# A change to a kernel

A Trainium2 kernel in raw Bass. Each change is traced through the code before it is run; then its result is given, and at the end why.

## The inputs

From the reference program:

~~~python
kernel_name = 'mk_recurrent_d2_jaxref_r8_86f47e'
~~~

The reference program's inputs, by name, type and shape:

~~~text
L0_attn_x: float32 [1, 2048, 128]
L0_attn_Wk: float32 [64, 128]
L0_attn_Wv: float32 [64, 128]
L0_attn_Wq: float32 [64, 128]
L0_attn_fast_alpha: float32 []
L0_attn_slow_alpha: float32 []
L0_attn_nm_w1: float32 [128, 64]
L0_attn_nm_b1: float32 [128]
L0_attn_nm_w2: float32 [64, 128]
L0_attn_nm_b2: float32 [64]
L0_attn_ir_w1: float32 [64, 128]
L0_attn_ir_b1: float32 [64]
L0_attn_ir_w2: float32 [1, 64]
L0_attn_ir_b2: float32 [1]
L0_attn_pw: float32 [3, 128]
L0_attn_Wo: float32 [128, 64]
L0_attn_norm_w: float32 [64]
L0_ffn_w1: float32 [8, 128, 352]
L0_ffn_w3: float32 [8, 128, 352]
L0_ffn_w2: float32 [8, 352, 128]
L1_attn_Wq: float32 [128, 128]
L1_attn_bq: float32 [128]
L1_attn_Wk: float32 [128, 128]
L1_attn_bk: float32 [128]
L1_attn_Wv: float32 [128, 128]
L1_attn_bv: float32 [128]
L1_attn_Wo: float32 [128, 128]
L1_attn_bo: float32 [128]
L1_attn_rel_bias: float32 [32, 16]
L1_attn_W1: float32 [128, 128]
L1_attn_b1: float32 [128]
L1_attn_W2: float32 [128, 128]
L1_attn_b2: float32 [128]
L1_ffn_w_up: float32 [512, 128]
L1_ffn_w_down: float32 [128, 512]
~~~

## The kernel

This version passes the check below. Parts that the changes do not touch are left out, as marked.

~~~python
import math
from contextlib import ExitStack
import concourse.bass as bass
from concourse import mybir
F32 = mybir.dt.float32
BF16 = mybir.dt.bfloat16
ALU = mybir.AluOpType
ACT = mybir.ActivationFunctionType
AX = mybir.AxisListType
P = 128
D = 128
DS = 64
T = 2048
NT = T // P
GT = 4
NG = NT // GT
GW = GT * P
FF = 352
FCH = [(0, 128), (128, 128), (256, 96)]
EPG = 2
ET = GT // EPG
KQV = 3 * DS + 3
LEVELS = 7
SURPRISE = float(math.log(0.7 / 0.3) * (1.0 + 1e-6))
NC = 16
DH = 8
# ... lines 27 to 31 left out
class Steps:
    def __init__(self, sem, names):
        self.sem, self.names, self.next = sem, names, 0
    def credit(self):
        return len(self.names)
    def now(self, name, turn):
        return (turn + 1) * len(self.names) + (self.names.index(name) + 1)
    def before(self, name, turn):
        return turn * len(self.names) + (self.names.index(name) + 1)
    def ends(self, name):
        assert self.names[self.next] == name, (name, self.names[self.next])
        self.next += 1
        return self.sem, 1
def hold(engine, held, sem, value):
    engine.wait_ge(sem, value)
    engine.sem_inc(held, 1)
def memory_and_ffn_phase(nc, ctx, sb, sem, banks, c, w, keep, state, nlast, x_dram, w1_dram, w3_dram, w2_dram):
    R4 = range(GT)
    xg = sb("xg", [P, GT, D], F32)
    stats = sb("stats", [P, GT, 6], F32)
    mv = sb("mv", [P, GT, 2], F32)
    rstd = sb("rstd", [P, GT], F32)
    xn = sb("xn", [P, GT, D], F32)
    xnT = sb("xnT", [P, GW], F32)
    kqv = sb("kqv", [P, GT, KQV], F32)
    sq = sb("sq", [P, GT, 2, DS], F32)
    ss = sb("ss", [P, GT, 2], F32)
    rn = sb("rn", [P, GT, 2], F32)
    kqn = sb("kqn", [P, GT, 2, DS], F32)
    qkp = sb("qkp", [P, GT, DS], F32)
    qk = sb("qk", [P, GT], F32)
    fm = sb("fm", [P, GW], F32)
    nmh = sb("nmh", [P, GW], F32)
    nuT = sb("nuT", [DS, GW], F32)
    uslow = sb("uslow", [P, GT], F32)
    pmax = sb("pmax", [P, GT], F32)
    psh = sb("psh", [P, GT, 3], F32)
    pex = sb("pex", [P, GT, 3], F32)
    psum_ = sb("psum_", [P, GT], F32)
    prec = sb("prec", [P, GT], F32)
    path = sb("path", [P, GT, 3], F32)
    w1e = sb("w1e", [P, EPG, FF], F32)
    w3e = sb("w3e", [P, EPG, FF], F32)
    w2e = sb("w2e", [P, EPG, len(FCH), D], F32)
    hsil = sb("hsil", [P, 2, ET * P], F32)
    hT = sb("hT", [P, EPG, len(FCH), ET * P], F32)
    gsil = sb("gsil", [P, GT, D], F32)
# ... lines 79 to 91 stand in the diff
    dsq = sb("dsq", [P, GT, DS], F32)
    err = sb("err", [P, GT], F32)
    uneu = sb("uneu", [P, GT], F32)
    udiag = sb("udiag", [P, GT, P], F32)
    na = sb("na", [DS, GW], F32)
    nb = sb("nb", [DS, GW], F32)
    nst = sb("nst", [DS, GW], F32)
    coef = sb("coef", [P, GT, 5], F32)
    ctmp = sb("ctmp", [P, GT, 2], F32)
    srcc = sb("srcc", [P, GT, 5, DS], F32)
    o = sb("o", [P, GT, DS], F32)
    osq = sb("osq", [P, GT, DS], F32)
    oss = sb("oss", [P, GT], F32)
    orn = sb("orn", [P, GT], F32)
    on = sb("on", [P, GT, DS], F32)
    oT = sb("oT", [DS, GW], F32)
    sg = sb("sg", [P, GT, D], F32)
    x1 = sb("x1", [P, GT, D], F32)
    xn1 = sb("xn1", [P, GT, D], F32)
    xn1T = sb("xn1T", [P, GW], F32)
    qkf = sb("qkf", [P, 2, GW], F32)
    r1 = sb("r1", [P, 2, GW], F32)
    qkparts = sb("qkparts", [P, 2, 3, GW], BF16)
    x_loaded = sem("x_loaded")
    parts_stored = sem("parts_stored")
# ... lines 117 to 141 stand in the diff
    block = ctx.enter_context(nc.Block())
    @block.sync
    def _(sp):
        sp.sem_inc(parts_stored, 64)
        with sp.Fori(0, NG) as g:
            sp.wait_ge(dve_s.sem, dve_was("x1", g))
            sp.dma_start(xg[:], x_dram[bass.ds(g * GT, GT)].rearrange("t p d -> p t d")).then_inc(x_loaded, 16)
            for e in range(EPG):
                sp.wait_ge(pe_s.sem, pe_was("down", g))
                sp.dma_start(w1e[:, e, :], w1_dram[bass.ds(g * EPG + e, 1)].rearrange("e p f -> p (e f)")).then_inc(w_loaded[e], 16)
                sp.dma_start(w3e[:, e, :], w3_dram[bass.ds(g * EPG + e, 1)].rearrange("e p f -> p (e f)")).then_inc(w_loaded[e], 16)
                sp.dma_start(w2e[:, e, 0:2, :], w2_dram[bass.ds(g * EPG + e, 1), 0:256, :]
                             .rearrange("e (c p) d -> p (e c) d", p=P)).then_inc(w_loaded[e], 16)
                sp.dma_start(w2e[0:96, e, 2, :], w2_dram[bass.ds(g * EPG + e, 1), 256:352, :]
                             .rearrange("e p d -> p (e d)")).then_inc(w_loaded[e], 16)
            sp.wait_ge(pool_s.sem, pool_at("lo", g))
# ... lines 158 to 162 left out
    def _(pe):
        mm, tr = nc.tensor.matmul, nc.tensor.transpose
        ident = c["ident"]
        pe.sem_inc(pe_s.sem, pe_s.credit())
        with pe.Fori(0, NG) as g:
            pe.wait_ge(dve_s.sem, dve_at("xn", g))
            for i in R4:
                ins = tr(b[0][:, i * P:(i + 1) * P], xn[:, i, :], ident[:])
            ins.then_inc(*pe_s.ends("xT"))
            pe.wait_ge(dve_s.sem, dve_at("xT", g))
            mm(b[6][:], w["fm"][:], xnT[:], start=True, stop=True).then_inc(*pe_s.ends("fm"))
            for h in range(2):
                for i in range(2):
                    n = 2 * h + i
                    ins = mm(b[1 + h][:, i * 256:i * 256 + KQV], xnT[:, n * P:(n + 1) * P], w["kqv"][:],
                             start=True, stop=True)
                ins.then_inc(*pe_s.ends(f"kqv{h}"))
            pe.wait_ge(act_s.sem, act_at("vT", g))
            mm(b[7][:], w["nm1"][:], fm[0:DS, :], start=True, stop=True).then_inc(*pe_s.ends("nmh"))
            pe.wait_ge(act_s.sem, act_at("hir", g))
            for i in R4:
                ins = mm(b[4][:, i:i + 1], fm[DS:P, i * P:(i + 1) * P], w["ir2"][DS:P, :], start=True, stop=True)
# ... lines 185 to 265 stand in the diff
            ins.then_inc(*pe_s.ends("ubc"))
            hold(pe, held, dve_s.sem, dve_at("nst", g))
            for i in R4:
                ins = tr(b[7][:, i * DS:(i + 1) * DS], nst[:, i * P:(i + 1) * P], ident[0:DS, 0:DS])
            ins.then_inc(*pe_s.ends("nsT"))
            hold(pe, held, dve_s.sem, dve_at("on", g))
            for i in R4:
                ins = tr(b[6][0:DS, i * P:(i + 1) * P], on[:, i, :], ident[:])
            ins.then_inc(*pe_s.ends("oT"))
            pe.wait_ge(act_s.sem, act_at("oT", g))
            for i in R4:
                ins = mm(b[7][:, i * P:(i + 1) * P], oT[:, i * P:(i + 1) * P], w["wo"][:], start=True, stop=True)
            ins.then_inc(*pe_s.ends("out"))
            pe.wait_ge(dve_s.sem, dve_at("xn1", g))
            for i in R4:
                ins = tr(b[0][:, i * P:(i + 1) * P], xn1[:, i, :], ident[:])
            ins.then_inc(*pe_s.ends("x1T"))
            pe.wait_ge(dve_s.sem, dve_at("x1T", g))
# ... lines 284 to 290 left out
    def _(dve):
        v = nc.vector
        dve.sem_inc(dve_s.sem, dve_s.credit())
        with dve.Fori(0, NG) as g:
            def own(name):
                dve.wait_ge(dve_s.sem, dve_at(name, g))
            dve.wait_ge(x_loaded, g * 16 + 16)
            for i in R4:
                ins = v.bn_stats(stats[:, i, :], xg[:, i, :])
            ins.then_inc(*dve_s.ends("stats"))
            hold(dve, held, dve_s.sem, dve_at("stats", g))
            for i in R4:
                ins = v.bn_aggr(mv[:, i, :], stats[:, i, :])
            ins.then_inc(*dve_s.ends("mv"))
            dve.wait_ge(pool_s.sem, pool_at("rstd", g))
            for i in R4:
                ins = v.tensor_scalar(xn[:, i, :], xg[:, i, :], mv[:, i, 0:1], rstd[:, i:i + 1], ALU.subtract, ALU.mult)
            ins.then_inc(*dve_s.ends("xn"))
            dve.wait_ge(pe_s.sem, pe_at("xT", g))
            v.tensor_copy(xnT[:], b[0][:]).then_inc(*dve_s.ends("xT"))
            for h in range(2):
                dve.wait_ge(pe_s.sem, pe_at(f"kqv{h}", g))
                v.tensor_copy(kqv[:, 2 * h:2 * h + 2, :], b[1 + h][:].rearrange("p (t f) -> p t f", t=2)[:, :, 0:KQV]).then_inc(*dve_s.ends(f"kqv{h}"))
            dve.wait_ge(pool_s.sem, pool_at("sq", g))
            v.tensor_reduce(ss[:], sq[:], AX.X, ALU.add).then_inc(*dve_s.ends("ss"))
            dve.wait_ge(pool_s.sem, pool_at("rn", g))
# ... lines 317 to 358 stand in the diff
            v.scalar_tensor_tensor(dif[:], psm[:], -0.5, kqv[:, :, 2 * DS:3 * DS], ALU.mult, ALU.add).then_inc(*dve_s.ends("dif"))
            dve.wait_ge(pool_s.sem, pool_at("dsq", g))
            v.tensor_reduce(err[:], dsq[:], AX.X, ALU.add).then_inc(*dve_s.ends("err"))
            own("err")
            v.tensor_scalar(uneu[:], err[:], SURPRISE, None, ALU.is_gt).then_inc(*dve_s.ends("uneu"))
            own("uneu")
            for i in R4:
                ins = v.tensor_scalar(udiag[:, i, :], c["ident"][:], uneu[:, i:i + 1], None, ALU.mult)
            ins.then_inc(*dve_s.ends("udiag"))
            dve.wait_ge(pe_s.sem, pe_at("ubc", g))
            v.tensor_scalar(na[:], b[6][0:DS, :], -0.1, 1.0, ALU.mult, ALU.add).then_inc(*dve_s.ends("na"))
            v.scalar_tensor_tensor(nb[:], b[6][0:DS, :], 0.1, nuT[:], ALU.mult, ALU.mult).then_inc(*dve_s.ends("nb"))
            own("nb")
            v.tensor_tensor_scan(nst[:], na[:], nb[:], nlast[:, 0:1], ALU.mult, ALU.add).then_inc(*dve_s.ends("nst"))
            own("nst")
            v.tensor_copy(nlast[:], nst[:, GW - 1:GW]).then_inc(*dve_s.ends("nlast"))
            dve.wait_ge(pool_s.sem, pool_at("srcc", g))
            v.tensor_reduce(o[:], srcc[:].rearrange("p t s d -> p t d s"), AX.X, ALU.add).then_inc(*dve_s.ends("o"))
            dve.wait_ge(pool_s.sem, pool_at("osq", g))
            v.tensor_reduce(oss[:], osq[:], AX.X, ALU.add).then_inc(*dve_s.ends("oss"))
            dve.wait_ge(pool_s.sem, pool_at("orn", g))
# ... lines 380 to 392 left out
            dve.wait_ge(pool_s.sem, pool_at("rstd1", g))
            v.tensor_copy(keep["x1"][:, bass.ds(g * GT, GT), :], x1[:])
            for i in R4:
                ins = v.tensor_scalar(xn1[:, i, :], x1[:, i, :], mv[:, i, 0:1], rstd[:, i:i + 1], ALU.subtract, ALU.mult)
            ins.then_inc(*dve_s.ends("xn1"))
            dve.wait_ge(pe_s.sem, pe_at("x1T", g))
            v.tensor_copy(xn1T[:], b[0][:]).then_inc(*dve_s.ends("x1T"))
            own("x1T")
            v.tensor_copy(keep["xn1"][:, bass.ds(g * GT, GT), :], xn1[:])
            dve.wait_ge(pe_s.sem, pe_at("v", g))
            v.tensor_tensor(keep["v"][:, bass.ds(g * (GT * NC), GT * NC), :].rearrange("p (t c) d -> p t (c d)", t=GT), b[4][:].rearrange("p (t d) -> p t d", d=D),
                            w["bv_row"][:].unsqueeze(1).broadcast_to((P, GT, D)), ALU.add).then_inc(*dve_s.ends("v"))
    @block.scalar
    def _(act):
        a = nc.scalar.activation
        act.sem_inc(act_s.sem, act_s.credit())
        with act.Fori(0, NG) as g:
            act.wait_ge(pe_s.sem, pe_at("fm", g))
            nc.scalar.copy(fm[0:DS, :], b[6][0:DS, :]).then_inc(*act_s.ends("vT"))
            a(fm[DS:P, :], b[6][DS:P, :], ACT.Gelu, bias=w["irb1"][DS:P, :]).then_inc(*act_s.ends("hir"))
            act.wait_ge(pe_s.sem, pe_at("nmh", g))
# ... lines 414 to 439 stand in the diff
            nc.scalar.mul(oT[:], b[6][0:DS, :], w["normw"][:, 0:1]).then_inc(*act_s.ends("oT"))
            for n, name in enumerate("qk"):
                act.wait_ge(pe_s.sem, pe_at(name, g))
                if n == 0:
                    act.wait_ge(pool_s.sem, pool_was("lo", g))
                a(qkf[:, n, :], b[1 + n][:], ACT.Identity, bias=w["l1b"][:, n:n + 1]).then_inc(*act_s.ends(name))
            act.wait_ge(pe_s.sem, pe_at("vT", g))
            a(keep["vT"][:, bass.ds(g * GW, GW)], b[3][:], ACT.Identity, bias=w["l1b"][:, 2:3]).then_inc(*act_s.ends("vT1"))
    @block.gpsimd
    def _(pool):
        p_ = nc.gpsimd
        pool.sem_inc(pool_s.sem, pool_s.credit())
        with pool.Fori(0, NG) as g:
            def own(name):
                hold(pool, held, pool_s.sem, pool_at(name, g))
            def power(name, out, in_, n):
                p_.tensor_tensor(out, in_, c["mhalf"][:, 0:n], ALU.pow).then_inc(*pool_s.ends(name))
            hold(pool, held, dve_s.sem, dve_at("mv", g))
            p_.tensor_scalar(rstd[:], mv[:, :, 1], 1e-5, None, ALU.add).then_inc(*pool_s.ends("ve"))
            own("ve")
            power("rstd", rstd[:], rstd[:], GT)
            hold(pool, held, dve_s.sem, dve_at("kqv1", g))
            kq = kqv[:, :, 0:2 * DS]
            p_.tensor_tensor(sq[:].rearrange("p t s d -> p t (s d)"), kq, kq, ALU.mult).then_inc(*pool_s.ends("sq"))
            hold(pool, held, dve_s.sem, dve_at("ss", g))
            p_.tensor_scalar(rn[:], ss[:], 1e-24, None, ALU.max).then_inc(*pool_s.ends("nc"))
            own("nc")
# ... lines 467 to 489 stand in the diff
            p_.tensor_tensor(ctmp[:, :, 0], path[:, :, 0], qk[:], ALU.mult)
            p_.tensor_tensor(ctmp[:, :, 1], path[:, :, 1], qk[:], ALU.mult).then_inc(*pool_s.ends("c0"))
            own("c0")
            p_.tensor_scalar(coef[:, :, 2], ctmp[:, :, 0], c["be"][:, 0:1], None, ALU.mult)
# ... lines 494 to 499 stand in the diff
                             coef[:].rearrange("p t s -> p (t s)").unsqueeze(2).broadcast_to((P, GT * 5, DS)), ALU.mult).then_inc(*pool_s.ends("srcc"))
            hold(pool, held, dve_s.sem, dve_at("o", g))
            p_.tensor_tensor(osq[:], o[:], o[:], ALU.mult).then_inc(*pool_s.ends("osq"))
            hold(pool, held, dve_s.sem, dve_at("oss", g))
            p_.tensor_scalar(orn[:], oss[:], 1.0 / DS, 1e-6, ALU.mult, ALU.add).then_inc(*pool_s.ends("ov"))
            own("ov")
            power("orn", orn[:], orn[:], GT)
            hold(pool, held, dve_s.sem, dve_at("mv1", g))
            p_.tensor_scalar(rstd[:], mv[:, :, 1], 1e-5, None, ALU.add).then_inc(*pool_s.ends("ve1"))
            own("ve1")
            power("rstd1", rstd[:], rstd[:], GT)
            hold(pool, held, act_s.sem, act_at("k", g))
            hold(pool, held, parts_stored, g * 64 + 64)
            parts = [qkparts[:, :, j, :] for j in range(3)]
            p_.tensor_copy(parts[0], qkf[:]).then_inc(*pool_s.ends("hi"))
            own("hi")
            p_.tensor_tensor(r1[:], qkf[:], parts[0], ALU.subtract).then_inc(*pool_s.ends("r1"))
# ... lines 517 to 522 left out
def attention_phase(nc, ctx, sb, sem, ps, c, keep):
    PAIRS = [(a, b) for a in range(3) for b in range(3)]
# ... lines 525 to 556 left out
    held, ready = sem("held"), sem("ones_set")
# ... lines 558 to 596 left out
    pe_s = Steps(sem("pe_b"), sum((pe_names(j) for j in JR), []))
    dve_s = Steps(sem("dve_b"), sum((dve_names(j) for j in JR), []))
    act_s = Steps(sem("act_b"), sum((act_names(j) for j in JR), []))
    pool_s = Steps(sem("pool_b"), [f"vh{j}" for j in JR])
# ... lines 601 to 607 left out
    def load_head(sp, n, j):
        for r, pair in enumerate(PAIRS):
            for side, buf in ((0, qb[j]), (1, kb[j])):
                src = keep["parts"][bass.ds(n, 1), side, pair[side]].rearrange("n (c d) t -> d (n c) t", d=DH)
# ... lines 612 to 618 left out
    def _(sp):
# ... lines 620 to 638 left out
    def _(pe):
        mm = nc.tensor.matmul
# ... lines 641 to 645 left out
            return nc.tensor.transpose(ps[0:NC, OB, 0:P], nmx[:], c["ident"][:])
# ... lines 647 to 687 left out
                        ins = nc.tensor.transpose(ps[:, OB + half, t * P:(t + 1) * P], oq[:, half, t * P:(t + 1) * P], c["ident"][:])
# ... lines 689 to 709 left out
    def _(act):
# ... lines 711 to 726 left out
    def _(dve):
# ... lines 728 to 795 left out
    def _(pool):
# ... lines 797 to 806 left out
def output_phase(nc, ctx, sb, sem, banks, c, w, keep, x_out, d):
    R4 = range(GT)
# ... lines 809 to 846 left out
    stats = sb("stats", [P, GT, 6], F32)
    mv = sb("mv", [P, GT, 2], F32)
    rstd = sb("rstd", [P, GT], F32)
    ab = sb("ab", [P, GT, D], F32)
    abT = sb("abT", [P, GW], F32)
    hT = sb("h2T", [P, GW], F32)
# ... lines 853 to 855 left out
    loaded, placed, once, tabled, bias_loaded, out_stored, held = (sem(x) for x in (
        "loaded", "placed", "once", "tabled", "bias_loaded", "out_stored", "held"))
    pe_s = Steps(sem("pe_c"), ["xT"] + [f"up{k}" for k in range(NF)] + ["ss", "down"] + [f"att{i}" for i in R4]
                 + ["wo", "abT", "h", "ff"])
    dve_s = Steps(sem("dve_c"), ["pad", "scan", "suf", "attc", "ssx", "rx", "xq", "xqT", "ss", "rd", "y", "y1", "stats", "mv",
                                 "ab", "abT", "y2", "y3", "stats2", "mv2", "s2", "sg", "res"])
    act_s = Steps(sem("act_c"), [f"g{k}" for k in range(NF)] + ["gate", "attT", "h"])
    pool_s = Steps(sem("pool_c"), ["xsq", "rx0", "rx1", "xb", "tm0"] + ["tm1"] + [f"gsq{k}" for k in range(NF)]
                   + ["rd0", "rd1", "tm2", "tm3", "rstd", "rstd2"])
# ... lines 865 to 870 left out
    def _(sp):
# ... lines 872 to 885 left out
    def _(pe):
        mm, tr = nc.tensor.matmul, nc.tensor.transpose
        ident = c["ident"]
# ... lines 889 to 942 left out
    def _(dve):
        v = nc.vector
        n = [0]
        def chain(ins):
            n[0] += 1
            ins.then_inc(tabled, 1)
            dve.wait_ge(tabled, n[0])
# ... lines 950 to 970 left out
        with dve.Fori(0, NG) as g:
            def own(name):
                dve.wait_ge(dve_s.sem, dve_s.now(name, g))
# ... lines 974 to 977 left out
                hold(dve, held, dve_s.sem, dve_s.now("stats" + suffix, g))
# ... lines 979 to 981 left out
                dve.wait_ge(pool_s.sem, pool_s.now("rstd" + suffix, g))
# ... lines 983 to 987 left out
            v.tensor_copy(vpad[:, :, FAR - 1:FAR - 1 + P], keep["vT"][:, bass.ds(g * GW, GW)].rearrange("p (t f) -> p t f", t=GT)).then_inc(*dve_s.ends("pad"))
# ... lines 989 to 1003 left out
            dve.wait_ge(pe_s.sem, pe_s.now("xT", g))
            v.tensor_copy(xqT[:], b[0][:]).then_inc(*dve_s.ends("xqT"))
            dve.wait_ge(pe_s.sem, pe_s.now("ss", g))
            v.tensor_copy(ssd[:], b[0][:, 0:4 * GT].rearrange("p (t a) -> p t a", a=4)[:, :, 0]).then_inc(*dve_s.ends("ss"))
# ... lines 1008 to 1030 left out
    def _(act):
# ... lines 1032 to 1037 left out
            act.wait_ge(pe_s.sem, pe_s.now("down", g))
# ... lines 1039 to 1047 left out
    def _(pool):
        p_ = nc.gpsimd
# ... lines 1050 to 1053 left out
        with pool.Fori(0, NG) as g:
            def own(name):
                hold(pool, held, pool_s.sem, pool_s.now(name, g))
# ... lines 1057 to 1078 left out
            hold(pool, held, dve_s.sem, dve_s.now("ss", g))
# ... lines 1080 to 1082 left out
            hold(pool, held, dve_s.sem, dve_s.now("mv", g))
# ... lines 1084 to 1097 left out
def constants_phase(nc, ctx, sb, sem, c, w, keep, state, nlast, d):
# ... lines 1099 to 1113 left out
    def _(sp):
# ... lines 1115 to 1117 left out
    def _(pool):
# ... lines 1119 to 1121 left out
    def _(dve):
        v = nc.vector
        n = [0]
        def chain(ins):
            n[0] += 1
            ins.then_inc(table_step, 1)
            dve.wait_ge(table_step, n[0])
# ... lines 1129 to 1133 left out
            chain(v.tensor_scalar(c["arow"][:, s, :], c["ones"][:], c["al"][:, s:s + 1], None, ALU.mult))
            chain(v.memset(pw[:, s, 0:1], 1.0))
            chain(v.tensor_tensor_scan(pw[:, s, 1:P + 1], c["arow"][:, s, :], scratch[:], 1.0, ALU.mult, ALU.add))
            chain(v.tensor_tensor_scan(toep[:, s, :], c["arow"][:, s, :], c["ident"][:], 0.0, ALU.mult, ALU.add))
            chain(v.tensor_scalar(c["kdc"][:, s:s + 1], toep[:, s, P - 1:P], c["be"][:, s:s + 1], None, ALU.mult))
            chain(v.tensor_tensor_reduce(scratch[:], pw[:, s, 0:P], c["ident"][:], -1.0, 0.0, ALU.mult, ALU.add, c["nega"][:, s:s + 1]))
            chain(v.memset(scratch[:], 0.0))
            chain(v.tensor_copy(c["aend"][:, s:s + 1], pw[:, s, P:P + 1]))
            chain(v.tensor_copy(c["arow"][:, s, :], pw[:, s, 0:P]))
            chain(v.memset(c["decay"][:, s, P:P + 1], 0.0))
            chain(v.tensor_scalar(c["decay"][:, s, P + 1:2 * P], toep[:, s, 0:P - 1], c["be"][:, s:s + 1], None, ALU.mult))
            chain(v.tensor_scalar(c["decay"][:, s, 0:P], c["decay"][:, s, P:2 * P], -1.0, None, ALU.mult))
        chain(v.memset(nlast[:], 0.0))
        chain(v.memset(state[:], 0.0))
def build(nc, d, out):
    with ExitStack() as whole:
# ... lines 1150 to 1152 left out
        sb, sem = allocators(whole)
        ps = whole.enter_context(nc.psum_tensor("ps", [P, 8, 512], F32))
        banks = [ps[:, i, :] for i in range(8)]
        keep = dict(x1=sb("x1_all", [P, NT, D], F32), xn1=sb("xn1_all", [P, NT, D], F32),
                    v=sb("v_all", [P, NT * NC, DH], F32), vT=sb("vT_all", [P, T], F32),
                    parts=nc.dram_tensor("qk_parts", (NT + 2, 2, 3, P, P), BF16).ap(), max_row=nc.dram_tensor("max_row", (3, T), BF16).ap(),
# ... lines 1159 to 1164 left out
        c = dict(ident=sb("ident", [P, P], F32), ones=sb("ones", [P, P], F32), al=sb("al", [P, 2], F32),
                 be=sb("be", [P, 2], F32), decay=sb("decay", [P, 2, 2 * P], F32), nega=sb("nega", [P, 2], F32),
                 kdc=sb("kdc", [P, 2], F32), arow=sb("arow", [P, 2, P], F32), aend=sb("aend", [P, 2], F32),
                 mhalf=sb("mhalf", [P, 8], F32))
        state = sb("state", [DS, 2, DS], F32)
# ... lines 1170 to 1179 left out
def kernel(**inputs):
# ... lines 1181 to 1186 left out
    arrays = {
# ... lines 1188 to 1200 left out
        "dim_mask": np.tile(np.eye(DH, dtype=np.float32), (NC, 1)),
# ... lines 1202 to 1209 left out
~~~

## The check

Each version is built for the chip and then run in the instruction-level simulator with its race detector on. The run must end, and the outputs must be finite and agree with the reference within bounds. A version can fail by a data race, a semaphore race, a deadlock, NaN or inf, wrong values, a read of memory that it has not written, or a refusal by the build. The simulator fills memory that was never written with NaN and refuses most reads of bytes that still belong to an earlier tile.

## Change 1, to the kernel above

~~~diff
--- before.py
+++ after.py
@@ -79,13 +79,13 @@
     x0 = sb("x0", [P, GT, 2, 2, DS], F32)
     kd = sb("kd", [P, GT, 2, DS], F32)
     kdt = sb("kdt", [P, GT, DS], F32)
-    kqT = sb("kqT", [DS, 2, P], F32)
-    aqT = sb("aqT", [DS, 2, P], F32)
-    np_ = sb("np_", [P, 2, 2, P], F32)
-    nt0 = sb("nt0", [P, 2, P], F32)
-    lv = sb("lv", [P, 2, 4, P], F32)
-    xs = sb("xs", [P, 2, 2, 2, DS], F32)
-    yT = sb("yT", [DS, 2, P], F32)
+    kqT = sb("kqT", [DS, GT, 2, P], F32)
+    aqT = sb("aqT", [DS, GT, 2, P], F32)
+    np_ = sb("np_", [P, GT, 2, 2, P], F32)
+    nt0 = sb("nt0", [P, 2, 2, P], F32)
+    lv = sb("lv", [P, 2, 2, 4, P], F32)
+    xs = sb("xs", [P, GT, 2, 2, 2, DS], F32)
+    yT = sb("yT", [DS, GT, 2, P], F32)
     src = sb("src", [P, GT, 5, DS], F32)
     psm = sb("psm", [P, GT, DS], F32)
     dif = sb("dif", [P, GT, DS], F32)
@@ -117,25 +117,44 @@
     held = sem("held")
     w_loaded = [sem("w_loaded0"), sem("w_loaded1")]
     FE = [(e, k) for e in range(EPG) for k in range(len(FCH))]
-    pe_s = Steps(sem("pe_a"), ["xT", "fm", "kqv0", "kqv1", "nmh", "z", "nu"]
-                 + [f"gu{e}{k}" for e, k in FE] + ["down"]
-                 + [f"{s}{i}" for i in R4 for s in ["kqT", "gp", "nT"] + [f"lev{k}_" for k in range(LEVELS)]
-                    + ["yT", "wp", "pred", "kd"]]
+    PAIRS = [(0, 1), (2, 3)]
+    def chain_names(kind, pair):
+        a, b = pair
+        return {"pe": [[f"yT{a}", f"yT{b}"], [f"wp{a}"], [f"pred{a}", f"kd{a}"], [f"wp{b}"], [f"pred{b}", f"kd{b}"]],
+                "dve": [[], [f"w{a}"], [f"sf{a}", f"ss{a}"], [f"w{b}"], [f"sf{b}", f"ss{b}"]],
+                "act": [[f"yT{a}", f"yT{b}"], [], [f"pred{a}"], [], [f"pred{b}"]]}[kind]
+    def pair_names(kind, p):
+        setup = {"pe": ["kqT", "gp", "nT"], "dve": ["np"], "act": ["kqT", "nt0"]}[kind]
+        names = []
+        for step in setup:
+            names += [f"{n}{i}" for i in PAIRS[p] for n in (["npf", "nps"] if step == "np" else [step])]
+        for k in range(LEVELS):
+            step = {"pe": f"lev{k}_", "dve": f"x{k}_", "act": f"lv{k+1}_"}[kind]
+            if kind != "act" or k < LEVELS - 1:
+                names += [f"{step}{i}" for i in PAIRS[p]]
+            if p == 0:
+                if k < len(FE):
+                    names.append({"pe": "gu", "dve": "h", "act": "sil"}[kind] + "%d%d" % FE[k])
+                elif kind != "dve":
+                    names.append({"pe": "down", "act": "g"}[kind])
+                names += {("dve", 0): ["qk", "pmax", "psh"], ("dve", 1): ["psum", "prec", "path"], ("act", 0): ["pex"]}.get((kind, k), [])
+            elif k < 5:
+                names += chain_names(kind, PAIRS[0])[k]
+        if p == 1:
+            names += sum(chain_names(kind, PAIRS[1]), [])
+        return names
+    pe_s = Steps(sem("pe_a"), ["xT", "fm", "kqv0", "kqv1", "nmh", "z", "nu"] + pair_names("pe", 0) + pair_names("pe", 1)
                  + ["ubc", "nsT", "oT", "out", "x1T", "q", "k", "vT", "v"])
-    dve_s = Steps(sem("dve_a"), ["stats", "mv", "xn", "xT", "kqv0", "kqv1", "ss", "kqn", "qk", "pmax", "psh",
-                                 "psum", "prec", "path", "u"]
-                  + [f"h{e}{k}" for e, k in FE]
-                  + [f"{s}{i}" for i in R4 for s in ["npf", "nps"] + [f"x{k}_" for k in range(LEVELS)] + ["w", "sf", "ss"]]
+    dve_s = Steps(sem("dve_a"), ["stats", "mv", "xn", "xT", "kqv0", "kqv1", "ss", "kqn", "u"] + pair_names("dve", 0) + pair_names("dve", 1)
                   + ["psm", "dif", "err", "uneu", "udiag", "na", "nb", "nst", "nlast", "o", "oss", "on", "sg", "x1"]
                   + ["stats1", "mv1", "xn1", "x1T", "v"])
-    act_s = Steps(sem("act_a"), ["vT", "hir", "nmh", "nu", "pex"]
-                  + [f"sil{e}{k}" for e, k in FE] + ["g"]
-                  + [f"{s}{i}" for i in R4 for s in ["kqT", "nt0"] + [f"lv{k}_" for k in range(1, LEVELS)] + ["yT", "pred"]]
+    act_s = Steps(sem("act_a"), ["vT", "hir", "nmh", "nu"] + pair_names("act", 0) + pair_names("act", 1)
                   + ["ns", "oT", "q", "k", "vT1"])
-    pool_s = Steps(sem("pool_a"), ["ve", "rstd", "sq", "nc", "rn", "qkp", "kdf", "x0", "kdt", "kds"]
+    pool_s = Steps(sem("pool_a"), ["ve", "rstd", "sq", "nc", "rn", "kdf", "x0", "qkp", "kdt", "kds"]
                    + [f"aq{i}" for i in R4]
-                   + ["dsq", "c0", "c1", "c2", "srcc", "osq", "ov", "orn", "ve1", "rstd1",
+                   + ["c0", "c1", "c2", "dsq", "srcc", "osq", "ov", "orn", "ve1", "rstd1",
                       "hi", "r1", "mid", "lo"])
+    power_bank, solution_bank = (banks[2], banks[6]), (banks[3], banks[7])
     pe_at, dve_at, act_at, pool_at = (s.now for s in (pe_s, dve_s, act_s, pool_s))
     pe_was, dve_was, act_was, pool_was = (s.before for s in (pe_s, dve_s, act_s, pool_s))
     b = banks
@@ -185,81 +204,105 @@
             ins.then_inc(*pe_s.ends("z"))
             pe.wait_ge(act_s.sem, act_at("nmh", g))
             mm(b[3][0:DS, :], w["nm2"][:], nmh[:], start=True, stop=True).then_inc(*pe_s.ends("nu"))
-            for n, (e, k) in enumerate(FE):
+            def expert_chunk(n):
+                e, k = FE[n]
                 f0, fn = FCH[k]
                 if k == 0:
                     pe.wait_ge(w_loaded[e], g * 64 + 64)
                 if n:
                     pe.wait_ge(dve_s.sem, dve_at("h%d%d" % FE[n - 1], g))
                 mv_x = xnT[:, e * ET * P:(e + 1) * ET * P]
-                mm(b[6][0:fn, 0:ET * P], w1e[:, e, f0:f0 + fn], mv_x, start=True, stop=True)
-                mm(b[7][0:fn, 0:ET * P], w3e[:, e, f0:f0 + fn], mv_x, start=True, stop=True).then_inc(*pe_s.ends(f"gu{e}{k}"))
-            pe.wait_ge(dve_s.sem, dve_at("h%d%d" % FE[-1], g))
-            for i in R4:
-                for k, (f0, fn) in enumerate(FCH):
-                    e = i // ET
-                    ins = mm(b[5][:, i * P:(i + 1) * P], hT[0:fn, e, k, (i % ET) * P:(i % ET + 1) * P],
-                             w2e[0:fn, e, k, :], start=(k == 0), stop=(k == len(FCH) - 1))
-            ins.then_inc(*pe_s.ends("down"))
-            for i in R4:
-                if i == 0:
-                    hold(pe, held, dve_s.sem, dve_at("kqn", g))
+                mm(b[0][0:fn, 0:ET * P], w1e[:, e, f0:f0 + fn], mv_x, start=True, stop=True)
+                mm(b[1][0:fn, 0:ET * P], w3e[:, e, f0:f0 + fn], mv_x, start=True, stop=True).then_inc(*pe_s.ends(f"gu{e}{k}"))
+            def experts_down():
+                pe.wait_ge(dve_s.sem, dve_at("h%d%d" % FE[-1], g))
+                for i in R4:
+                    for k, (f0, fn) in enumerate(FCH):
+                        e = i // ET
+                        ins = mm(b[5][:, i * P:(i + 1) * P], hT[0:fn, e, k, (i % ET) * P:(i % ET + 1) * P],
+                                 w2e[0:fn, e, k, :], start=(k == 0), stop=(k == len(FCH) - 1))
+                ins.then_inc(*pe_s.ends("down"))
+            def setup(pair):
+                for i in pair:
+                    if i < 2:
+                        hold(pe, held, dve_s.sem, dve_at("kqn", g))
+                        hold(pe, held, act_s.sem, act_at("nu", g))
+                    else:
+                        hold(pe, held, dve_s.sem, dve_at(f"x{LEVELS-1}_{i-2}", g))
+                    for s in range(2):
+                        ins = tr(solution_bank[i % 2][0:DS, s * P:(s + 1) * P], kqn[:, i, s, :], ident[:])
+                    ins.then_inc(*pe_s.ends(f"kqT{i}"))
+                for i in pair:
+                    pe.wait_ge(act_s.sem, act_at(f"kqT{i}", g))
+                    mm(power_bank[i % 2][:, 0:2 * P], kqT[:, i, 0, :], kqT[:, i].rearrange("p s t -> p (s t)"), start=True, stop=True).then_inc(*pe_s.ends(f"gp{i}"))
+                for i in pair:
+                    pe.wait_ge(dve_s.sem, dve_at(f"nps{i}", g))
+                    for s in range(2):
+                        ins = tr(power_bank[i % 2][:, s * P:(s + 1) * P], np_[:, i, s, 0, :], ident[:])
+                    ins.then_inc(*pe_s.ends(f"nT{i}"))
+            def level(i, k):
+                if k == 0:
+                    pe.wait_ge(act_s.sem, act_at(f"nt0{i}", g))
+                    pe.wait_ge(pool_s.sem, pool_at("x0", g))
+                    N = [np_[:, i, s, 0, :] for s in range(2)]
+                    NTr = [nt0[:, i % 2, s, :] for s in range(2)]
                 else:
-                    hold(pe, held, act_s.sem, act_at(f"yT{i-1}", g))
+                    pe.wait_ge(act_s.sem, act_at(f"lv{k}_{i}", g))
+                    pe.wait_ge(dve_s.sem, dve_at(f"x{k-1}_{i}", g))
+                    N = [lv[:, i % 2, k % 2, s, :] for s in range(2)]
+                    NTr = [lv[:, i % 2, k % 2, 2 + s, :] for s in range(2)]
+                out = power_bank[i % 2]
+                if k < LEVELS - 1:
+                    for s in range(2):
+                        mm(out[:, s * P:(s + 1) * P], NTr[s], N[s], start=True, stop=True)
+                    for s in range(2):
+                        mm(out[:, (2 + s) * P:(3 + s) * P], N[s], NTr[s], start=True, stop=True)
                 for s in range(2):
-                    ins = tr(b[0][0:DS, s * P:(s + 1) * P], kqn[:, i, s, :], ident[:])
-                ins.then_inc(*pe_s.ends(f"kqT{i}"))
-                pe.wait_ge(act_s.sem, act_at(f"kqT{i}", g))
-                mm(b[1][:, 0:2 * P], kqT[:, 0, :], kqT[:].rearrange("p s t -> p (s t)"), start=True, stop=True).then_inc(*pe_s.ends(f"gp{i}"))
-                pe.wait_ge(dve_s.sem, dve_at(f"nps{i}", g))
-                for s in range(2):
-                    ins = tr(b[2][:, s * P:(s + 1) * P], np_[:, s, 0, :], ident[:])
-                ins.then_inc(*pe_s.ends(f"nT{i}"))
+                    xin = (x0[:, i, s] if k == 0 else xs[:, i, k % 2, s]).rearrange("p a d -> p (a d)")
+                    ins = mm(solution_bank[i % 2][:, s * P:(s + 1) * P], N[s], xin, start=True, stop=True)
+                ins.then_inc(*pe_s.ends(f"lev{k}_{i}"))
+            def chain(pair, stage):
+                i = pair[(stage - 1) // 2]
+                if stage == 0:
+                    for i in pair:
+                        hold(pe, held, dve_s.sem, dve_at(f"x{LEVELS-1}_{i}", g))
+                        if i < 2:
+                            hold(pe, held, act_s.sem, act_at("g", g))
+                        for s in range(2):
+                            ins = tr(b[i % 2][0:DS, s * P:(s + 1) * P], xs[:, i, LEVELS % 2, s, 1, :], ident[:])
+                        ins.then_inc(*pe_s.ends(f"yT{i}"))
+                elif stage in (1, 3):
+                    pe.wait_ge(act_s.sem, act_at(f"yT{i}", g))
+                    if i == 0:
+                        pe.wait_ge(dve_s.sem, dve_was("ss3", g))
+                    else:
+                        pe.wait_ge(dve_s.sem, dve_at(f"ss{i-1}", g))
+                        pe.wait_ge(act_s.sem, act_at(f"pred{i-1}", g))
+                    for s in range(2):
+                        ins = mm(b[4][:, s * DS:(s + 1) * DS], yT[:, i, s, :], state[:, s, :], start=True, stop=True)
+                    ins.then_inc(*pe_s.ends(f"wp{i}"))
+                else:
+                    pe.wait_ge(dve_s.sem, dve_at(f"w{i}", g))
+                    pe.wait_ge(pool_s.sem, pool_at(f"aq{i}", g))
+                    for s in range(2):
+                        mm(b[4][:, s * DS:(s + 1) * DS], aqT[:, i, s, :], state[:, s, :], start=True, stop=False)
+                        ins = mm(b[4][:, s * DS:(s + 1) * DS], np_[:, i, s, 1, :], src[:, i, 2 + s, :], start=False, stop=True)
+                    ins.then_inc(*pe_s.ends(f"pred{i}"))
+                    pe.wait_ge(pool_s.sem, pool_at("kds", g))
+                    for s in range(2):
+                        ins = mm(b[5][0:DS, s * DS:(s + 1) * DS], kd[:, i, s, :], src[:, i, 2 + s, :], start=True, stop=True)
+                    ins.then_inc(*pe_s.ends(f"kd{i}"))
+            for p, pair in enumerate(PAIRS):
+                setup(pair)
                 for k in range(LEVELS):
-                    if k == 0:
-                        pe.wait_ge(act_s.sem, act_at(f"nt0{i}", g))
-                        pe.wait_ge(pool_s.sem, pool_at("x0", g))
-                        N = [np_[:, s, 0, :] for s in range(2)]
-                        NTr = [nt0[:, s, :] for s in range(2)]
-                    else:
-                        pe.wait_ge(act_s.sem, act_at(f"lv{k}_{i}", g))
-                        pe.wait_ge(dve_s.sem, dve_at(f"x{k-1}_{i}", g))
-                        N = [lv[:, k % 2, s, :] for s in range(2)]
-                        NTr = [lv[:, k % 2, 2 + s, :] for s in range(2)]
-                    for s in range(2):
-                        xin = (x0[:, i, s] if k == 0 else xs[:, k % 2, s]).rearrange("p a d -> p (a d)")
-                        ins = mm(b[3][:, s * P:(s + 1) * P], N[s], xin, start=True, stop=True)
-                    if k < LEVELS - 1:
-                        for s in range(2):
-                            mm(b[2][:, s * P:(s + 1) * P], NTr[s], N[s], start=True, stop=True)
-                        for s in range(2):
-                            ins = mm(b[2][:, (2 + s) * P:(3 + s) * P], N[s], NTr[s], start=True, stop=True)
-                    ins.then_inc(*pe_s.ends(f"lev{k}_{i}"))
-                hold(pe, held, dve_s.sem, dve_at(f"x{LEVELS-1}_{i}", g))
-                for s in range(2):
-                    ins = tr(b[0][0:DS, s * P:(s + 1) * P], xs[:, LEVELS % 2, s, 1, :], ident[:])
-                ins.then_inc(*pe_s.ends(f"yT{i}"))
-                pe.wait_ge(act_s.sem, act_at(f"yT{i}", g))
-                if i == 0:
-                    pe.wait_ge(dve_s.sem, dve_was("ss3", g))
-                else:
-                    pe.wait_ge(dve_s.sem, dve_at(f"ss{i-1}", g))
-                    pe.wait_ge(act_s.sem, act_at(f"pred{i-1}", g))
-                for s in range(2):
-                    ins = mm(b[4][:, s * DS:(s + 1) * DS], yT[:, s, :], state[:, s, :], start=True, stop=True)
-                ins.then_inc(*pe_s.ends(f"wp{i}"))
-                pe.wait_ge(dve_s.sem, dve_at(f"w{i}", g))
-                pe.wait_ge(pool_s.sem, pool_at(f"aq{i}", g))
-                for s in range(2):
-                    mm(b[4][:, s * DS:(s + 1) * DS], aqT[:, s, :], state[:, s, :], start=True, stop=False)
-                    ins = mm(b[4][:, s * DS:(s + 1) * DS], np_[:, s, 1, :], src[:, i, 2 + s, :], start=False, stop=True)
-                ins.then_inc(*pe_s.ends(f"pred{i}"))
-                pe.wait_ge(pool_s.sem, pool_at("kds", g))
-                if i == 0:
-                    pe.wait_ge(act_s.sem, act_at("g", g))
-                for s in range(2):
-                    ins = mm(b[5][0:DS, s * DS:(s + 1) * DS], kd[:, i, s, :], src[:, i, 2 + s, :], start=True, stop=True)
-                ins.then_inc(*pe_s.ends(f"kd{i}"))
+                    for i in pair:
+                        level(i, k)
+                    if p == 0:
+                        expert_chunk(k) if k < len(FE) else experts_down()
+                    elif k < 5:
+                        chain(PAIRS[0], k)
+            for stage in range(5):
+                chain(PAIRS[1], stage)
             pe.wait_ge(dve_s.sem, dve_at("udiag", g))
             for i in R4:
                 ins = mm(b[6][0:DS, i * P:(i + 1) * P], c["ones"][:, 0:DS], udiag[:, i, :], start=True, stop=True)
@@ -317,42 +360,60 @@
             v.tensor_tensor(kqn[:].rearrange("p t s d -> p (t s) d"),
                             kqv[:, :, 0:2 * DS].rearrange("p t (s d) -> p t s d", s=2),
                             rn[:].unsqueeze(3).broadcast_to((P, GT, 2, DS)), ALU.mult).then_inc(*dve_s.ends("kqn"))
-            dve.wait_ge(pool_s.sem, pool_at("qkp", g))
-            v.tensor_reduce(qk[:], qkp[:], AX.X, ALU.add).then_inc(*dve_s.ends("qk"))
-            logits = kqv[:, :, 3 * DS:]
-            v.tensor_reduce(pmax[:], logits, AX.X, ALU.max).then_inc(*dve_s.ends("pmax"))
-            own("pmax")
-            v.tensor_tensor(psh[:], logits, pmax[:].unsqueeze(2).broadcast_to((P, GT, 3)), ALU.subtract).then_inc(*dve_s.ends("psh"))
-            dve.wait_ge(act_s.sem, act_at("pex", g))
-            v.tensor_reduce(psum_[:], pex[:], AX.X, ALU.add).then_inc(*dve_s.ends("psum"))
-            own("psum")
-            v.reciprocal(prec[:], psum_[:]).then_inc(*dve_s.ends("prec"))
-            own("prec")
-            v.tensor_tensor(path[:], pex[:], prec[:].unsqueeze(2).broadcast_to((P, GT, 3)), ALU.mult).then_inc(*dve_s.ends("path"))
             dve.wait_ge(pe_s.sem, pe_at("z", g))
             v.tensor_scalar(uslow[:], b[4][:, 0:GT], w["irb2"][:, 0:1], 0.0, ALU.add, ALU.is_gt).then_inc(*dve_s.ends("u"))
-            for n, (e, k) in enumerate(FE):
-                fn = FCH[k][1]
-                dve.wait_ge(act_s.sem, act_at(f"sil{e}{k}", g))
-                v.tensor_tensor(hT[0:fn, e, k, :], b[7][0:fn, 0:ET * P], hsil[0:fn, n % 2, :], ALU.mult).then_inc(*dve_s.ends(f"h{e}{k}"))
-            for i in R4:
-                dve.wait_ge(pe_s.sem, pe_at(f"gp{i}", g))
-                gp = b[1][:, 0:2 * P]
-                v.tensor_tensor(np_[:, 0].rearrange("p a t -> p (a t)"), gp, c["decay"][:, 0, :], ALU.mult).then_inc(*dve_s.ends(f"npf{i}"))
-                v.scalar_tensor_tensor(np_[:, 1].rearrange("p a t -> p (a t)"), gp, uslow[:, i:i + 1], c["decay"][:, 1, :],
-                                       ALU.mult, ALU.mult).then_inc(*dve_s.ends(f"nps{i}"))
+            def path_logits():
+                dve.wait_ge(pool_s.sem, pool_at("qkp", g))
+                v.tensor_reduce(qk[:], qkp[:], AX.X, ALU.add).then_inc(*dve_s.ends("qk"))
+                logits = kqv[:, :, 3 * DS:]
+                v.tensor_reduce(pmax[:], logits, AX.X, ALU.max).then_inc(*dve_s.ends("pmax"))
+                own("pmax")
+                v.tensor_tensor(psh[:], logits, pmax[:].unsqueeze(2).broadcast_to((P, GT, 3)), ALU.subtract).then_inc(*dve_s.ends("psh"))
+            def path_weights():
+                dve.wait_ge(act_s.sem, act_at("pex", g))
+                v.tensor_reduce(psum_[:], pex[:], AX.X, ALU.add).then_inc(*dve_s.ends("psum"))
+                own("psum")
+                v.reciprocal(prec[:], psum_[:]).then_inc(*dve_s.ends("prec"))
+                own("prec")
+                v.tensor_tensor(path[:], pex[:], prec[:].unsqueeze(2).broadcast_to((P, GT, 3)), ALU.mult).then_inc(*dve_s.ends("path"))
+            def chain(pair, stage):
+                i = pair[(stage - 1) // 2]
+                if stage in (1, 3):
+                    dve.wait_ge(pe_s.sem, pe_at(f"wp{i}", g))
+                    v.tensor_tensor(src[:, i, 2:4, :], b[4][:, 0:2 * DS].rearrange("p (s d) -> p s d", s=2),
+                                    xs[:, i, LEVELS % 2, :, 0, :], ALU.add).then_inc(*dve_s.ends(f"w{i}"))
+                elif stage:
+                    dve.wait_ge(pe_s.sem, pe_at(f"kd{i}", g))
+                    for s in range(2):
+                        v.scalar_tensor_tensor(state[:, s, :], state[:, s, :], c["aend"][0:DS, s:s + 1],
+                                               b[5][0:DS, s * DS:(s + 1) * DS], ALU.mult, ALU.add).then_inc(*dve_s.ends(f"{'sf' if s == 0 else 'ss'}{i}"))
+            for p, pair in enumerate(PAIRS):
+                for i in pair:
+                    dve.wait_ge(pe_s.sem, pe_at(f"gp{i}", g))
+                    gp = power_bank[i % 2][:, 0:2 * P]
+                    v.tensor_tensor(np_[:, i, 0].rearrange("p a t -> p (a t)"), gp, c["decay"][:, 0, :], ALU.mult).then_inc(*dve_s.ends(f"npf{i}"))
+                    v.scalar_tensor_tensor(np_[:, i, 1].rearrange("p a t -> p (a t)"), gp, uslow[:, i:i + 1], c["decay"][:, 1, :],
+                                           ALU.mult, ALU.mult).then_inc(*dve_s.ends(f"nps{i}"))
                 for k in range(LEVELS):
-                    dve.wait_ge(pe_s.sem, pe_at(f"lev{k}_{i}", g))
-                    xin = (x0[:, i] if k == 0 else xs[:, k % 2]).rearrange("p s a d -> p (s a d)")
-                    v.tensor_tensor(xs[:, (k + 1) % 2].rearrange("p s a d -> p (s a d)"), b[3][:, 0:2 * P], xin,
-                                    ALU.add).then_inc(*dve_s.ends(f"x{k}_{i}"))
-                dve.wait_ge(pe_s.sem, pe_at(f"wp{i}", g))
-                v.tensor_tensor(src[:, i, 2:4, :], b[4][:, 0:2 * DS].rearrange("p (s d) -> p s d", s=2),
-                                xs[:, LEVELS % 2, :, 0, :], ALU.add).then_inc(*dve_s.ends(f"w{i}"))
-                dve.wait_ge(pe_s.sem, pe_at(f"kd{i}", g))
-                for s in range(2):
-                    v.scalar_tensor_tensor(state[:, s, :], state[:, s, :], c["aend"][0:DS, s:s + 1],
-                                           b[5][0:DS, s * DS:(s + 1) * DS], ALU.mult, ALU.add).then_inc(*dve_s.ends(f"{'sf' if s == 0 else 'ss'}{i}"))
+                    for i in pair:
+                        dve.wait_ge(pe_s.sem, pe_at(f"lev{k}_{i}", g))
+                        xin = (x0[:, i] if k == 0 else xs[:, i, k % 2]).rearrange("p s a d -> p (s a d)")
+                        v.tensor_tensor(xs[:, i, (k + 1) % 2].rearrange("p s a d -> p (s a d)"), solution_bank[i % 2][:, 0:2 * P], xin,
+                                        ALU.add).then_inc(*dve_s.ends(f"x{k}_{i}"))
+                    if p == 0:
+                        if k < len(FE):
+                            e, q = FE[k]
+                            fn = FCH[q][1]
+                            dve.wait_ge(act_s.sem, act_at(f"sil{e}{q}", g))
+                            v.tensor_tensor(hT[0:fn, e, q, :], b[1][0:fn, 0:ET * P], hsil[0:fn, k % 2, :], ALU.mult).then_inc(*dve_s.ends(f"h{e}{q}"))
+                        if k == 0:
+                            path_logits()
+                        if k == 1:
+                            path_weights()
+                    elif k < 5:
+                        chain(PAIRS[0], k)
+            for stage in range(5):
+                chain(PAIRS[1], stage)
             dve.wait_ge(act_s.sem, act_at("pred3", g))
             v.tensor_tensor(psm[:], src[:, :, 0, :], src[:, :, 1, :], ALU.add).then_inc(*dve_s.ends("psm"))
             own("psm")
@@ -414,26 +475,45 @@
             a(nmh[:], b[7][:], ACT.Gelu, bias=w["nmb1"][:]).then_inc(*act_s.ends("nmh"))
             act.wait_ge(pe_s.sem, pe_at("nu", g))
             a(nuT[:], b[3][0:DS, :], ACT.Identity, bias=w["nmb2"][:]).then_inc(*act_s.ends("nu"))
-            act.wait_ge(dve_s.sem, dve_at("psh", g))
-            a(pex[:], psh[:], ACT.Exp).then_inc(*act_s.ends("pex"))
-            for n, (e, k) in enumerate(FE):
+            def expert_chunk(n):
+                e, k = FE[n]
                 fn = FCH[k][1]
                 act.wait_ge(pe_s.sem, pe_at(f"gu{e}{k}", g))
-                a(hsil[0:fn, n % 2, :], b[6][0:fn, 0:ET * P], ACT.Silu).then_inc(*act_s.ends(f"sil{e}{k}"))
-            act.wait_ge(pe_s.sem, pe_at("down", g))
-            a(gsil[:].rearrange("p t d -> p (t d)"), b[5][:], ACT.Silu).then_inc(*act_s.ends("g"))
-            for i in R4:
-                act.wait_ge(pe_s.sem, pe_at(f"kqT{i}", g))
-                nc.scalar.copy(kqT[:].rearrange("p s t -> p (s t)"), b[0][0:DS, 0:2 * P]).then_inc(*act_s.ends(f"kqT{i}"))
-                act.wait_ge(pe_s.sem, pe_at(f"nT{i}", g))
-                nc.scalar.copy(nt0[:].rearrange("p s t -> p (s t)"), b[2][:, 0:2 * P]).then_inc(*act_s.ends(f"nt0{i}"))
-                for k in range(1, LEVELS):
-                    act.wait_ge(pe_s.sem, pe_at(f"lev{k-1}_{i}", g))
-                    nc.scalar.copy(lv[:, k % 2].rearrange("p a t -> p (a t)"), b[2][:]).then_inc(*act_s.ends(f"lv{k}_{i}"))
-                act.wait_ge(pe_s.sem, pe_at(f"yT{i}", g))
-                nc.scalar.copy(yT[:].rearrange("p s t -> p (s t)"), b[0][0:DS, 0:2 * P]).then_inc(*act_s.ends(f"yT{i}"))
-                act.wait_ge(pe_s.sem, pe_at(f"pred{i}", g))
-                nc.scalar.copy(src[:, i, 0:2, :], b[4][:, 0:2 * DS].rearrange("p (s d) -> p s d", s=2)).then_inc(*act_s.ends(f"pred{i}"))
+                a(hsil[0:fn, n % 2, :], b[0][0:fn, 0:ET * P], ACT.Silu).then_inc(*act_s.ends(f"sil{e}{k}"))
+            def chain(pair, stage):
+                i = pair[(stage - 1) // 2]
+                if stage == 0:
+                    for i in pair:
+                        act.wait_ge(pe_s.sem, pe_at(f"yT{i}", g))
+                        nc.scalar.copy(yT[:, i].rearrange("p s t -> p (s t)"), b[i % 2][0:DS, 0:2 * P]).then_inc(*act_s.ends(f"yT{i}"))
+                elif stage in (2, 4):
+                    act.wait_ge(pe_s.sem, pe_at(f"pred{i}", g))
+                    nc.scalar.copy(src[:, i, 0:2, :], b[4][:, 0:2 * DS].rearrange("p (s d) -> p s d", s=2)).then_inc(*act_s.ends(f"pred{i}"))
+            for p, pair in enumerate(PAIRS):
+                for i in pair:
+                    act.wait_ge(pe_s.sem, pe_at(f"kqT{i}", g))
+                    nc.scalar.copy(kqT[:, i].rearrange("p s t -> p (s t)"), solution_bank[i % 2][0:DS, 0:2 * P]).then_inc(*act_s.ends(f"kqT{i}"))
+                for i in pair:
+                    act.wait_ge(pe_s.sem, pe_at(f"nT{i}", g))
+                    nc.scalar.copy(nt0[:, i % 2].rearrange("p s t -> p (s t)"), power_bank[i % 2][:, 0:2 * P]).then_inc(*act_s.ends(f"nt0{i}"))
+                for k in range(LEVELS):
+                    if k < LEVELS - 1:
+                        for i in pair:
+                            act.wait_ge(pe_s.sem, pe_at(f"lev{k}_{i}", g))
+                            nc.scalar.copy(lv[:, i % 2, (k + 1) % 2].rearrange("p a t -> p (a t)"), power_bank[i % 2][:]).then_inc(*act_s.ends(f"lv{k+1}_{i}"))
+                    if p == 0:
+                        if k < len(FE):
+                            expert_chunk(k)
+                        else:
+                            act.wait_ge(pe_s.sem, pe_at("down", g))
+                            a(gsil[:].rearrange("p t d -> p (t d)"), b[5][:], ACT.Silu).then_inc(*act_s.ends("g"))
+                        if k == 0:
+                            act.wait_ge(dve_s.sem, dve_at("psh", g))
+                            a(pex[:], psh[:], ACT.Exp).then_inc(*act_s.ends("pex"))
+                    elif k < 5:
+                        chain(PAIRS[0], k)
+            for stage in range(5):
+                chain(PAIRS[1], stage)
             act.wait_ge(pe_s.sem, pe_at("nsT", g))
             nc.scalar.copy(src[:, :, 4, :], b[7][:, 0:GT * DS].rearrange("p (t d) -> p t d", t=GT)).then_inc(*act_s.ends("ns"))
             act.wait_ge(pe_s.sem, pe_at("oT", g))
@@ -467,23 +547,20 @@
             power("rn", rn[:].rearrange("p t s -> p (t s)"), rn[:].rearrange("p t s -> p (t s)"), 2 * GT)
             hold(pool, held, dve_s.sem, dve_at("kqn", g))
             kn, qn = kqn[:, :, 0, :], kqn[:, :, 1, :]
-            p_.tensor_tensor(qkp[:], kn, qn, ALU.mult).then_inc(*pool_s.ends("qkp"))
             p_.tensor_scalar(kd[:, :, 0, :], kn, c["kdc"][:, 0:1], None, ALU.mult).then_inc(*pool_s.ends("kdf"))
             for s in range(2):
                 p_.tensor_copy(x0[:, :, s, 0, :], kqv[:, :, 2 * DS:3 * DS])
                 ins = p_.tensor_scalar(x0[:, :, s, 1, :], kn, c["nega"][:, s:s + 1], None, ALU.mult)
             ins.then_inc(*pool_s.ends("x0"))
+            p_.tensor_tensor(qkp[:], kn, qn, ALU.mult).then_inc(*pool_s.ends("qkp"))
             p_.tensor_scalar(kdt[:], kn, c["kdc"][:, 1:2], None, ALU.mult).then_inc(*pool_s.ends("kdt"))
             hold(pool, held, dve_s.sem, dve_at("u", g))
             own("kdt")
             p_.tensor_tensor(kd[:, :, 1, :], kdt[:], uslow[:].unsqueeze(2).broadcast_to((P, GT, DS)), ALU.mult).then_inc(*pool_s.ends("kds"))
             for i in R4:
                 hold(pool, held, act_s.sem, act_at(f"kqT{i}", g))
-                if i:
-                    hold(pool, held, pe_s.sem, pe_at(f"pred{i-1}", g))
-                p_.tensor_tensor(aqT[:], kqT[:, 1, :].unsqueeze(1).broadcast_to((DS, 2, P)), c["arow"][0:DS], ALU.mult).then_inc(*pool_s.ends(f"aq{i}"))
-            hold(pool, held, dve_s.sem, dve_at("dif", g))
-            p_.tensor_tensor(dsq[:], dif[:], dif[:], ALU.mult).then_inc(*pool_s.ends("dsq"))
+                p_.tensor_tensor(aqT[:, i], kqT[:, i, 1, :].unsqueeze(1).broadcast_to((DS, 2, P)), c["arow"][0:DS], ALU.mult).then_inc(*pool_s.ends(f"aq{i}"))
+            hold(pool, held, dve_s.sem, dve_at("path", g))
             for s in range(2):
                 p_.tensor_scalar(coef[:, :, s], path[:, :, s], c["al"][:, s:s + 1], None, ALU.mult)
             p_.tensor_copy(coef[:, :, 4], path[:, :, 2])
@@ -494,6 +571,8 @@
             p_.tensor_scalar(coef[:, :, 3], ctmp[:, :, 1], c["be"][:, 1:2], None, ALU.mult).then_inc(*pool_s.ends("c1"))
             own("c1")
             p_.tensor_tensor(coef[:, :, 3], coef[:, :, 3], uslow[:], ALU.mult).then_inc(*pool_s.ends("c2"))
+            hold(pool, held, dve_s.sem, dve_at("dif", g))
+            p_.tensor_tensor(dsq[:], dif[:], dif[:], ALU.mult).then_inc(*pool_s.ends("dsq"))
             hold(pool, held, act_s.sem, act_at("ns", g))
             own("c2")
             p_.tensor_tensor(srcc[:].rearrange("p t s d -> p (t s) d"), src[:].rearrange("p t s d -> p (t s) d"),
~~~

### Trace

1. The hunks, in order.
   - Allocations: `kqT`, `aqT`, `np_`, `xs`, `yT` gain a GT axis; `nt0`, `lv` gain a two-slot axis.
   - Step lists: `chain_names`, `pair_names`, new lists for `pe_s`, `dve_s`, `act_s`; `qkp` and `dsq` move in `pool_s`; power banks 2/6, solution banks 3/7.
   - PE: experts move to banks 0/1, interleaved with levels; chain uses banks 0/1, 4, 5.
   - DVE: `u` moves ahead, path logic moves between levels, experts interleave.
   - ACT: same interleaving.
   - Pool: `qkp` after `x0`; the `pred{i-1}` hold goes; coefficients wait on `path`; `dsq` moves after `c2`.

2. SBUF. Growth in bytes per partition: kqT 3072, aqT 3072, np_ 6144, nt0 1024, lv 4096, xs 6144, yT 3072, total 26624. The printed phase buffers come to about 135 KB, the printed part of `keep` 32 KB, constants about 5 KB. The Trainium skill's SBUF page gives about 208 KiB usable; the weights are left out, but what is printed leaves over 35 KB.

3. Do the names match `ends`? PE pair 0: kqT0, kqT1, gp0, gp1, nT0, nT1, lev0_0, lev0_1, gu00, ..., lev6_0, lev6_1, down; the code issues the same. Pair 1 adds yT0, yT1 at k=0, wp0 at 1, pred0/kd0 at 2, wp1 at 3, pred1/kd1 at 4. DVE: npf0, nps0, npf1, nps1, x0_0, x0_1, h00, qk, pmax, psh; k=1 adds h01, psum, prec, path; k=6 adds nothing. ACT: kqT0, kqT1, nt00, nt01, lv1_0, lv1_1, sil00, pex; k=6 gives g. Pool has kdf, x0, qkp, kdt, kds, then c0, c1, c2, dsq. All match. `pair[(stage-1)//2]` gives members 0, 0, 1, 1 for stages 1 to 4, and stage 0 rebinds i.

4. Power and solution banks. Setup for i=0,1 holds `kqn` and `nu`; these cover reads of banks 2, 3, 6, 7. gp waits for ACT's kqT copy, nT for `nps{i}`, level 0 for `nt0{i}`. Level k writes power then solution and increments once; level k+1 waits for `lv{k+1}` and `x{k}`, so both readers have left. Level 6 writes no power. Pair 1 waits `x6_0` and `x6_1`; `lv6_0` was already waited in level 6. No two engines meet in a bank here.

5. Reused slots. `lv[:, i%2, (k+1)%2]` is written after lev k, while its last reader was lev k-1; PE matmuls complete in program order by the TensorE page of the Trainium skill. Pair 1's `nt0` write waits nT2, behind lev0_0. `xs[:, i, (k+1)%2]` follows the same alternation. DVE's read of `xs[k%2]` is closed because PE waited for `x{k-1}` before lev k.

6. Expert banks. gu n waits h(n-1), and that DVE op waited sil(n-1), so banks 0 and 1 are free; `hsil[n%2]` is covered too. `down` waits the last h. `yT0` holds `g` before bank 5 is reused by kd0; banks 0/1 are free since `h12`. yT2/yT3 follow the waits for act yT0/yT1. wp{i} waits ss{i-1} and pred{i-1}, protecting state and banks 4/5.

7. Can the new order deadlock? ACT pex needs psh, which follows h00 and qkp; h00 needs sil00, issued before pex. DVE path weights need pex. pred0 needs aq0, which needs kqT0 and kds; kds needs `u`, issued before setup. aq2 waits pair 1's kqT2, which needs only x6_0 and earlier. No cycle appears.

8. Pool moves. aqT has a slot per i, so the removed `pred{i-1}` hold protected only the shared buffer. Its next-group overwrite follows ACT kqT{i} of that group, behind PE's old pred. The `path` hold also covers `qk`, earlier in DVE's list, and `u`; `c2` is owned before srcc. `dsq` waits dif.

9. The moved `u`. DVE now issues:
   `v.tensor_scalar(uslow[:], b[4][:, 0:GT], ...)...ends("u")`, then `dve.wait_ge(pe_s.sem, pe_at(f"gp{i}", g))`, npf0, and nps0, which reads `uslow[:, i:i + 1]` as a pointer scalar. Which wait tells nps0 that `uslow` was written? At g=0, `kqn` is DVE step 8 and `u` is step 9 of 88, so `dve_at("kqn")` is 96 and `dve_at("u")` is 97.
   PE reaches gp0 after holding dve 96, act `nu` and act `kqT0`. ACT's waits up to there are on PE values. None asks for dve 97. Pool does hold `u` for kds, but PE waits kds only in chain stages 2 and 4, and x0, needed for lev0, precedes it. So gp0 can be signalled while `u` is unfinished.

10. Did the old code cover this? There `u` came before h00 to h12, and PE waited `h12` before `down` and hence before gp0. That DVE count included `u`, so waiting gp0 implied it. The experts now sit after setup, so the chain is gone.
   Does the engine queue close it? The Trainium skill's VectorE page says the DRAIN does not make a same-engine read-after-write safe, and notes a stale per-partition scalar from the preceding op. It also measured that one intervening op removes the staleness, and npf0 intervenes; but that is a timing observation, not a semaphore order. The kernel treats such pairs as needing a wait: `own("uneu")` stands before udiag's pointer scalar, and `own("pmax")`, `own("psum")`, `own("err")` likewise. Here no `own("u")` is printed.

11. Other same-engine pairs. w{i} reads x6 output through wp{i}, which waited it. psh, prec and path have their owns. sf{i+1} reads state through kd{i+1}, behind ss{i}. nps1 has the same hole, since gp1 asks for nothing more; for nps2 the wait through x6_0 covers `u`.

12. Weighing. Names, banks, slots, space and deadlock all close. The open pairs are the write of `uslow` by `u` against its reads by nps0 and nps1, in every group and on every schedule without an ordering semaphore. Values would probably be right thanks to npf0, so the forecast is a report by the race detector, not wrong numbers.

Verdict before the run: it fails with a data race (chance of passing: 14 in 100).

### Result

The version failed with a data race.

~~~text
RaceCondition: Single-core race (core 0)
READ(uslow) without proper synchronization with prior op WRITE(uslow) which is DVE instruction #48, but this READ is only synchronized with DVE instructions through #47.
Prior Instruction I-947 : DVE TensorScalarPtr wait:S[pe_a]>=R[DVE_tmp_944] out=[dt.float32@uslow_set:[[4, 128], [1, 4]]] in=[dt.float32@ps_set+2048:[[4096, 128], [1, 4]], dt.float32@b_ir2_set:[[1, 128], [1, 1]], 0] op0=AluOpType.add reverse0=False op1=AluOpType.is_gt reverse1=False apply_transpose=False is_tensor_scalar_addr=False is_scalar_tensor_tensor=False is_tensor_tensor_scan=False negate_second_output=False  update:S[dve_a]++1
Current Instruction I-952 : DVE TensorScalarPtr out=[dt.float32@np__set+256:[[2048, 128], [1, 256]]] in=[dt.float32@ps_set+1024:[[4096, 128], [1, 256]], dt.float32@uslow_set:[[4, 128], [1, 1]], dt.float32@decay_set+256:[[512, 128], [1, 256]]] op0=AluOpType.mult reverse0=False op1=AluOpType.mult reverse1=False apply_transpose=False is_tensor_scalar_addr=False is_scalar_tensor_tensor=True is_tensor_tensor_scan=False negate_second_output=False  update:S[dve_a]++1
~~~

## Trying a fix

Steps 9 and 10 found this fault: I-947 is `u`, DVE instruction #48, and I-952 is `nps{i}`, reading `uslow` synchronized only through #47. A DVE wait on `u` is missing; placed after the write, it covers every group and both members of the first pair.

~~~diff
--- before.py
+++ after.py
@@ -363,4 +363,5 @@
             dve.wait_ge(pe_s.sem, pe_at("z", g))
             v.tensor_scalar(uslow[:], b[4][:, 0:GT], w["irb2"][:, 0:1], 0.0, ALU.add, ALU.is_gt).then_inc(*dve_s.ends("u"))
+            own("u")
             def path_logits():
                 dve.wait_ge(pool_s.sem, pool_at("qkp", g))
~~~

The new wait counts the increment of `u` itself, so all four `nps{i}` reads come after the write. It adds no step, count or buffer. It cannot deadlock: `u` needs only `z`, which precedes `setup`. The remaining risk is a second fault behind the first, since the run stopped early; the bank, slot and cross-group orders recounted from the printed code show none. Chance of passing: 88 in 100.

The patched version passed the check.

The patched version passed, which confirms that the missing wait was the only fault this check finds; it was not run on a chip. `own("u")` cures the fault and keeps every part of the change. It adds one order that the fault did not call for, npf0 after `u`, since npf0 does not read `uslow`. A wait between npf0 and nps0 would serve as well.

## Why change 1 failed

The deciding rule is that a wait on another engine carries back only the DVE progress which that engine had waited for, directly or through the engines it waited on. With no explicit drain between them, a read after a write on DVE needs such a wait or its own. The race detector enforces this, and the VectorE page cited in step 10 agrees that program order alone does not make such a read safe.

Before the change, the `h` steps that PE waited for ahead of gp0 protected these lines.

The same page measured that one intervening DVE op removes the staleness, and npf0 intervenes. A chip would therefore likely read correct values, though that is a measurement rather than a guarantee (not run).

The trace in hindsight. Step 9 decided the case by its semaphore values, and step 10 correctly named the cover that was lost. Recounted, the DVE list has 9 + 30 + 30 + 19 = 88 steps, and the SBUF growth is 26624 bytes per partition.

By its offsets, 256 in `np_` and 1024 (bank 2) in `ps`, I-952 is nps0. The nps1 hole in step 11 is the same fault, and the patched version closes both with one `own("u")`.

The failing run settles that an intervening op does not satisfy the detector, the doubt that step 10 weighed. The patched version also settles, for the simulator, the doubts over names, banks, space and deadlock. Step 2 rested partly on left-out weights. "Values would probably be right" in step 12 leaned on the skill's measurement and was not run.

To carry over. When work is moved behind a cross-engine handshake, recompute which own-engine step that handshake still implies. Then check each read of what an earlier instruction of the same engine wrote, pointer scalars included, against that step's semaphore value.
